# A change to a kernel

A Trainium2 kernel in Tile for eight cores. Each change is traced through the code before it is run; then its result is given, and at the end why.

## The inputs

From the reference program:

~~~python
kernel_name = 'mk_prb_d1_jaxref_r8_56cd9b'
~~~

The reference program's inputs, by name, type and shape, before any split over the cores:

~~~text
L0_attn_query: bfloat16 [16, 512, 128]
L0_attn_W_qkv: bfloat16 [384, 128]
L0_attn_b_qkv: bfloat16 [384]
L0_attn_W_out: bfloat16 [128, 128]
L0_attn_b_out: bfloat16 [128]
L0_attn_quantum_weights: bfloat16 [4, 8, 8]
L0_attn_photonic_phases: bfloat16 [16, 128]
L0_attn_entanglement_gates: bfloat16 [3, 8, 4]
L0_attn_superposition_logits: bfloat16 [4]
L0_ffn_Wg: bfloat16 [128, 8]
L0_ffn_W1: bfloat16 [8, 128, 512]
L0_ffn_b1: bfloat16 [8, 512]
L0_ffn_W2: bfloat16 [8, 512, 128]
L0_ffn_b2: bfloat16 [8, 128]
~~~

## The kernel

This version passes the check below.

~~~python
import math
import concourse.bass as bass
import concourse.tile as tile
from concourse import mybir
from concourse.libnrt import PhysicalAddress, get_dma_mask_from_physical, logical_to_physical_core_id
from concourse.masks import make_identity
F32 = mybir.dt.float32
BF16 = mybir.dt.bfloat16
U16 = mybir.dt.uint16
I32 = mybir.dt.int32
AF = mybir.ActivationFunctionType
OP = mybir.AluOpType
AX = mybir.AxisListType
PI = math.pi
def input_shard_spec():
    return {"L0_attn_query": (("core_a", "core_b", "hbm"), None, None)}
def kernel(tc: tile.TileContext, ins: dict, outs: list) -> None:
    nc = tc.nc
    v, s, g, t, sy = nc.vector, nc.scalar, nc.gpsimd, nc.tensor, nc.sync
    ins = {k: h[:] for k, h in ins.items()}
    x = ins["L0_attn_query"].flatten_outer_dims()
    out = outs[0][:].flatten_outer_dims()
    with (
        tc.tile_pool(name="con", bufs=1) as con,
        tc.tile_pool(name="wk", bufs=2) as wk,
        tc.tile_pool(name="hp", bufs=3, space=bass.MemoryType.PSUM) as hp,
        tc.tile_pool(name="fp", bufs=1, space=bass.MemoryType.PSUM) as fp,
        tc.tile_pool(name="ap", bufs=4, space=bass.MemoryType.PSUM) as ap,
    ):
        def C(shape, dt, name, tag=None):
            return con.tile(shape, dt, name=name, tag=tag or name)
        idf = C([128, 128], F32, "idf")
        make_identity(nc, idf[:])
        idb = C([128, 128], BF16, "idb")
        v.tensor_copy(idb[:], idf[:])
        xr = C([128, 8, 128], BF16, "xr")
        xv = x.rearrange("(r q) c -> r q c", q=8)
        for k in range(4):
            (sy if k % 2 == 0 else s).dma_start(out=xr[k * 32:k * 32 + 32], in_=xv[k * 32:k * 32 + 32])
        gt = C([128, 3, 8, 4], BF16, "gt")
        sy.dma_start(out=gt[:].rearrange("p a b c -> p (a b c)"),
                     in_=ins["L0_attn_entanglement_gates"].rearrange("a b c -> (a b c)").partition_broadcast(128))
        qwt = C([128, 4, 64], BF16, "qwt")
        sy.dma_start(out=qwt[:].rearrange("p a b -> p (a b)"),
                     in_=ins["L0_attn_quantum_weights"].rearrange("a b c -> (a b c)").partition_broadcast(128))
        ph = C([128, 1], BF16, "ph")
        pp = ins["L0_attn_photonic_phases"]
        sy.dma_start(out=ph[:], in_=bass.AP(pp.tensor, pp.offset, [[0, 8], [129, 16], [1, 1]]))
        wqkv = C([128, 3, 128], BF16, "wqkv")
        sy.dma_start(out=wqkv[:], in_=ins["L0_attn_W_qkv"].rearrange("(k p) c -> p k c", p=128))
        bq = C([1, 384], BF16, "bq")
        sy.dma_start(out=bq[:], in_=ins["L0_attn_b_qkv"].unsqueeze(0))
        wg16 = C([128, 8], BF16, "wg16")
        sy.dma_start(out=wg16[:], in_=ins["L0_ffn_Wg"])
        b1 = C([8, 512], BF16, "b1")
        sy.dma_start(out=b1[:], in_=ins["L0_ffn_b1"])
        b2 = C([9, 128], BF16, "b2")
        sy.dma_start(out=b2[0:8], in_=ins["L0_ffn_b2"])
        sy.dma_start(out=b2[8:9], in_=ins["L0_attn_b_out"].unsqueeze(0))
        sl = C([128, 4], BF16, "sl")
        sy.dma_start(out=sl[:], in_=ins["L0_attn_superposition_logits"].partition_broadcast(128))
        wout = C([128, 128], BF16, "wout")
        sy.dma_start(out=wout[:], in_=ins["L0_attn_W_out"])
        w1 = C([128, 8, 512], BF16, "w1")
        w1d = ins["L0_ffn_W1"].rearrange("e c h -> c e h")
        w2 = C([128, 8, 4, 128], BF16, "w2")
        w2d = ins["L0_ffn_W2"].rearrange("e (p b) c -> p e b c", b=4)
        for e in range(0, 8, 2):
            sy.dma_start(out=w1[:, e:e + 2, :], in_=w1d[:, e:e + 2, :])
            sy.dma_start(out=w2[:, e:e + 2], in_=w2d[:, e:e + 2])
        z0 = C([128, 1], F32, "z0")
        v.memset(z0[:], 0.0)
        z1 = C([128, 1], F32, "z1")
        s.activation(z1[:], z0[:], AF.Sqrt)
        eps = C([128, 1], F32, "eps")
        v.memset(eps[:], 1e-5)
        ones = C([128, 128], BF16, "ones")
        g.memset(ones[:], 1.0)
        mg = C([128, 4], F32, "mg")
        v.tensor_reduce(out=mg[:], in_=idf[:].rearrange("p (a g d) -> p g a d", a=2, g=4), axis=AX.XY, op=OP.add)
        mq = C([128, 8], F32, "mq")
        v.tensor_reduce(out=mq[:], in_=idf[:].rearrange("p (h q j) -> p q h j", h=2, q=8), axis=AX.XY, op=OP.add)
        md = C([128, 2], F32, "md")
        v.tensor_reduce(out=md[:], in_=idf[:].rearrange("p (a b d) -> p b a d", a=4, b=2), axis=AX.XY, op=OP.add)
        def rsqrt(dst, a, n, its=2):
            yy = wk.tile([128, n], F32, name="yy", tag="yy%d" % n, bufs=1)
            v.tensor_scalar(dst.bitcast(I32), a.bitcast(I32), 1, None, OP.logical_shift_right)
            v.tensor_scalar(dst.bitcast(I32), dst.bitcast(I32), -1.0, 1597463007.0, OP.mult, OP.add)
            for _ in range(its):
                v.tensor_tensor(yy[:], dst, dst, OP.mult)
                v.scalar_tensor_tensor(yy[:], yy[:], -0.5, a, OP.mult, OP.mult)
                v.scalar_tensor_tensor(dst, yy[:], 1.5, dst, OP.add, OP.mult)
        st = C([128, 8, 6], F32, "st")
        mv = C([128, 8, 2], F32, "mv")
        for b in range(8):
            v.bn_stats(st[:, b, :], xr[:, b, :])
        for b in range(8):
            v.bn_aggr(mv[:, b, :], st[:, b, :])
        rstd = C([128, 8], F32, "rstd")
        ve = C([128, 8], F32, "ve")
        s.activation(ve[:], mv[:, :, 1], AF.Sqrt, bias=eps[:])
        v.reciprocal(rstd[:], ve[:])
        nmr = C([128, 8], F32, "nmr")
        v.scalar_tensor_tensor(nmr[:], mv[:, :, 0], -1.0, rstd[:], OP.mult, OP.mult)
        xn = C([128, 8, 128], F32, "xn")
        for b in range(8):
            if b % 2 == 0:
                v.tensor_scalar(xn[:, b, :], xr[:, b, :], mv[:, b, 0:1], rstd[:, b:b + 1], OP.subtract, OP.mult)
            else:
                lni = s.activation(xn[:, b, :], xr[:, b, :], AF.Identity, bias=nmr[:, b:b + 1], scale=rstd[:, b:b + 1])
        wqkT = C([128, 256], BF16, "wqkT")
        wvT = C([128, 128], F32, "wvT")
        wps = ap.tile([128, 3, 128], BF16, name="wps", tag="a")
        for k in range(3):
            t.transpose(wps[:, k, :], wqkv[:, k, :], idb[:])
        s.copy(wqkT[:], wps[:, 0:2, :].rearrange("p a b -> p (a b)"))
        s.copy(wvT[:], wps[:, 2, :])
        wg = C([128, 8], F32, "wg")
        v.tensor_copy(wg[:], wg16[:])
        b1p = hp.tile([128, 42], BF16, name="b1p", tag="h")
        b1r = b1[:].rearrange("e (p b) -> e b p", b=4)
        for hb in range(4):
            t.transpose(b1p[:, hb * 8:hb * 8 + 8], b1r[:, hb, :], idb[0:8, 0:8])
        t.transpose(b1p[:, 32:41], b2[:], idb[0:9, 0:9])
        b1t = C([128, 41], F32, "b1t")
        v.tensor_copy(b1t[:], b1p[:, 0:41])
        b2t = C([128, 8], F32, "b2t")
        v.tensor_scalar(b2t[:], b1t[:, 32:40], b1t[:, 40:41], None, OP.add)
        xT32 = C([128, 1024], F32, "xT32")
        xT16 = C([128, 1024], BF16, "xT16")
        xg32 = xT32[:].rearrange("c (p g) -> c g p", g=8)
        xg16 = xT16[:].rearrange("c (p g) -> c g p", g=8)
        for hh in range(2):
            xp = ap.tile([128, 4, 128], F32, name="xp", tag="a")
            for b in range(4):
                t.transpose(xp[:, b, :], xn[:, hh * 4 + b, :], idf[:])
            xci = s.copy(xT16[:, hh * 512:hh * 512 + 512], xp[:].rearrange("p a b -> p (a b)"))
            v.tensor_copy(xT32[:, hh * 512:hh * 512 + 512], xp[:].rearrange("p a b -> p (a b)"))
        ang = C([128, 91], F32, "ang")
        phf = C([128, 1], F32, "phf")
        v.tensor_copy(phf[:], ph[:])
        hp2 = C([128, 3, 7], F32, "hp2")
        v.tensor_scalar_mul(hp2[:], gt[:, :, 0:7, 1], 0.5)
        ht2 = C([128, 3, 7], F32, "ht2")
        v.tensor_scalar_mul(ht2[:], gt[:, :, 0:7, 0], 0.5)
        dl = C([128, 2, 6], F32, "dl")
        v.tensor_tensor(dl[:], hp2[:, 0:2, 1:7], hp2[:, 1:3, 0:6], OP.subtract)
        for c in range(2):
            ph_c = -c * PI / 2
            v.tensor_scalar(ang[:, c * 7:c * 7 + 7], hp2[:, 0, :], -1.0, ph_c, OP.mult, OP.add)
            a7 = ang[:, 14:18].rearrange("p (k c) -> p k c", c=2)
            v.tensor_scalar(a7[:, :, c], hp2[:, 1:3, 6], -1.0, ph_c, OP.mult, OP.add)
            v.memset(ang[:, 18 + c:19 + c], ph_c)
            ad = ang[:, 20:44].rearrange("p (k c h) -> p k c h", k=2, c=2)
            v.tensor_scalar_add(ad[:, :, c, :], dl[:], ph_c)
            al = ang[:, 44:86].rearrange("p (c k i) -> p c k i", c=2, k=3)
            v.tensor_scalar_add(al[:, c], ht2[:], -(1 - 2 * c) * PI / 4)
        v.tensor_scalar(ang[:, 0:20], ang[:, 0:20], phf[:], None, OP.add)
        v.tensor_scalar_mul(ang[:, 86:87], phf[:], 2.0)
        v.tensor_scalar_add(ang[:, 87:91], qwt[:, :, 0], -PI / 2)
        rr = C([128, 91], F32, "rr")
        v.tensor_scalar_add(ang[:], ang[:], PI / 2)
        MG = 12582912.0
        v.tensor_scalar(rr[:], ang[:], 1.0 / (2 * PI), MG, OP.mult, OP.add)
        v.tensor_scalar_add(rr[:], rr[:], -MG)
        v.scalar_tensor_tensor(ang[:], rr[:], -2 * PI, ang[:], OP.mult, OP.add)
        PIF = 3.1415925
        v.tensor_scalar(ang[:], ang[:], PIF, -PIF, OP.min, OP.max)
        T = C([128, 91], F32, "T")
        with tc.issue_after(xci.ins):
            sin = s.activation(T[:], ang[:], AF.Sin)
        lam = C([128, 2, 3, 7], F32, "lam")
        v.tensor_scalar(lam[:].rearrange("p a b c -> p (a b c)"), T[:, 44:86], math.sqrt(2.0), -1.0, OP.mult, OP.add)
        le0 = C([128, 2, 7], F32, "le0")
        v.tensor_tensor(le0[:], lam[:, :, 0, :], T[:, 0:14].rearrange("p (c i) -> p c i", c=2), OP.mult)
        Td = T[:, 20:44].rearrange("p (k c h) -> p k c h", k=2, c=2)
        nsd = C([128, 2, 6], F32, "nsd")
        v.tensor_scalar_mul(nsd[:], Td[:, :, 1, :], -1.0)
        kap = C([128, 4], F32, "kap")
        v.tensor_tensor(kap[:], T[:, 87:91], T[:, 87:91], OP.mult)
        v.tensor_scalar(kap[:], kap[:], -0.0225, 0.0625, OP.mult, OP.add)
        lc = C([128, 4, 6], F32, "lc")
        for j, (c, co) in enumerate(((0, Td[:, 0, 0]), (1, Td[:, 0, 1]), (0, nsd[:, 0]), (1, Td[:, 0, 0]))):
            v.tensor_tensor(lc[:, j], co, lam[:, c, 1, 0:6], OP.mult)
        l7 = C([128, 2], F32, "l7")
        v.tensor_tensor(l7[:], lam[:, :, 1, 6], T[:, 14:16], OP.mult)
        dg = C([128, 46, 128], BF16, "dg", "qbd")
        def diag(h):
            cols = [Td[:, 0, 0, h:h + 1], Td[:, 0, 1, h:h + 1], nsd[:, 0, h:h + 1]] + [lc[:, j, h:h + 1] for j in range(4)]
            for j, col in enumerate(cols):
                g.tensor_scalar(dg[:, j * 6 + h, :], idb[:], col, 1.0, OP.mult, OP.mult)
        for h in range(5):
            diag(h)
        P2 = C([128, 2, 64], BF16, "P2")
        for c in range(2):
            v.tensor_tensor(P2[:, c], idb[:, 0:64], idb[:, 64:128], OP.add)
        cf = C([128, 27, 2], F32, "cf")
        v.tensor_copy(cf[:, 0:6, :].rearrange("p h c -> p c h"), Td[:, 1])
        v.tensor_copy(cf[:, 6:12, 0], nsd[:, 1])
        v.tensor_copy(cf[:, 6:12, 1], Td[:, 1, 0])
        v.tensor_copy(cf[:, 12:14, :], T[:, 16:20].rearrange("p (k c) -> p k c", c=2))
        for m in (0, 6):
            v.tensor_tensor(cf[:, 14 + m:20 + m, :].rearrange("p h c -> p c h"), cf[:, m:m + 6, :].rearrange("p h c -> p c h"),
                            lam[:, :, 2, 0:6], OP.mult)
        v.tensor_tensor(cf[:, 26, :], cf[:, 12, :], lam[:, :, 2, 6], OP.mult)
        rt = C([128, 27, 128], BF16, "rt", "D9")
        rt4 = rt[:].rearrange("p m (c x) -> p m c x", c=2)
        def regroup(eng, m0, m1):
            eng.tensor_tensor(rt4[:, m0:m1], P2[:].unsqueeze(1).to_broadcast([128, m1 - m0, 2, 64]),
                              cf[:, m0:m1, :].unsqueeze(3).to_broadcast([128, m1 - m0, 2, 64]), OP.mult)
        swp = C([128, 128], BF16, "swp")
        v.tensor_copy(swp[:, 0:64], idb[:, 64:128])
        v.tensor_scalar_mul(swp[:, 64:128], idb[:, 0:64], -1.0)
        qk16 = C([128, 16, 8, 16], BF16, "qk16", "Q4")
        sq = C([128, 8, 256], F32, "sq", "S16")
        ss = C([128, 8, 16], F32, "ss")
        nr = C([128, 8, 16], F32, "nr")
        pjs = []
        for pr in range(4):
            pj = ap.tile([128, 2, 256], F32, name="pj", tag="a")
            pjs.append(pj)
            t.matmul(pj[:], ones[0:1], bq[:, 0:256].unsqueeze(1).to_broadcast([1, 2, 256]), start=True, stop=False)
            for bb in range(2):
                ssm = t.matmul(pj[:, bb, :], xg16[:, pr * 2 + bb], wqkT[:], start=False, stop=(bb == 1))
            s.activation(sq[:, pr * 2:pr * 2 + 2, :], pj[:], AF.Square)
            ssr = v.tensor_reduce(out=ss[:, pr * 2:pr * 2 + 2, :],
                            in_=sq[:, pr * 2:pr * 2 + 2, :].rearrange("p b (h d) -> p b h d", d=16), axis=AX.X, op=OP.add)
        tmp = C([128, 8, 1024], BF16, "tmp")
        gate, last, pe_gate, gate_d, done = [sin], [sin], [ssm], [ssr], [None]
        units = [(0, 512, e) for e in range(8)] + [(512, 512, e) for e in range(7)]
        units += [(m0, 256, 7) for m0 in (512, 768)]
        def experts():
            def second(m0, w, e, hT):
                fo = fp.tile([128, 512], F32, name="fo", tag="f")
                for hb in range(4):
                    t.matmul(fo[:, 0:w], w2[:, e, hb, :], hT[:, hb, 0:w], start=(hb == 0), stop=(hb == 3))
                with tc.issue_after(gate_d[0].ins):
                    done[0] = v.scalar_tensor_tensor(tmp[:, e, m0:m0 + w], fo[:, 0:w], b2t[:, e:e + 1], cwB[:, e, m0:m0 + w], OP.add, OP.mult)
            prev = None
            for m0, w, e in units:
                w1r = w1[:, e, :].rearrange("c (p b) -> c b p", b=4)
                hT = wk.tile([128, 4, 512], BF16, name="hT", bufs=3)
                with tc.issue_after(gate[0].ins), tc.issue_after(pe_gate[0].ins):
                    for hb in range(4):
                        hps = hp.tile([128, 512], F32, name="hps", tag="h")
                        t.matmul(hps[:, 0:w], w1r[:, hb, :], xT16[:, m0:m0 + w], start=True, stop=True)
                        last[0] = s.activation(hT[:, hb, 0:w], hps[:, 0:w], AF.Gelu, bias=b1t[:, hb * 8 + e:hb * 8 + e + 1])
                yield
                if prev:
                    second(*prev)
                prev = (m0, w, e, hT)
                yield
            second(*prev)
        ffn = experts()
        def pump(n=1):
            for _ in range(int(2 * n)):
                next(ffn, None)
        pump()
        gps = fp.tile([128, 8, 8], F32, name="gps", tag="f")
        for q in range(8):
            t.matmul(gps[:, q, :], xT32[:, q * 128:q * 128 + 128], wg[:], start=True, stop=True)
        vn = C([128, 8, 128], F32, "vn")
        sqv = C([128, 8, 128], F32, "sqv")
        ssv = C([128, 8, 8], F32, "ssv")
        nrv = C([128, 8, 8], F32, "nrv")
        def project_v(hh):
            pv = hp.tile([128, 4, 128], F32, name="pv", tag="h")
            t.matmul(pv[:], ones[0:1], bq[:, 256:384].unsqueeze(1).to_broadcast([1, 4, 128]), start=True, stop=False)
            for b in range(4):
                t.matmul(pv[:, b, :], xg32[:, hh * 4 + b], wvT[:], start=False, stop=(b == 3))
            s.copy(vn[:, hh * 4:hh * 4 + 4, :], pv[:])
            s.activation(sqv[:, hh * 4:hh * 4 + 4, :], pv[:], AF.Square)
        project_v(0)
        ssf = ss[:].rearrange("p a b -> p (a b)")
        v.tensor_scalar_max(ssf, ssf, 1e-24)
        rsqrt(nr[:].rearrange("p a b -> p (a b)"), ssf, 128)
        for pr in range(4):
            qkm = v.tensor_tensor(qk16[:, :, pr * 2:pr * 2 + 2, :].rearrange("p h b d -> p b h d"),
                            pjs[pr][:].rearrange("p b (h d) -> p b h d", d=16),
                            nr[:, pr * 2:pr * 2 + 2, :].unsqueeze(3).to_broadcast([128, 2, 16, 16]), OP.mult)
        X = C([128, 8, 2, 128], BF16, "X", "xn")
        X2 = C([128, 7, 256], BF16, "X2")
        for hh in range(2):
            xp2 = ap.tile([128, 4, 2, 128], BF16, name="xp2", tag="a")
            for h4 in range(4):
                h = hh * 4 + h4
                for w in range(2):
                    xpi = t.transpose(xp2[:, h4, w, :], qk16[:, w * 8 + h].rearrange("p g d -> p (g d)"), idb[:])
            xi = v.tensor_copy(X[:, hh * 4:hh * 4 + 4], xp2[:])
            n = 4 - hh
            x2i = s.activation(X2[:, hh * 4:hh * 4 + n, :], xp2[:, 0:n].rearrange("p a b c -> p a (b c)"), AF.Square)
        gate[0], pe_gate[0] = x2i, xpi
        with tc.issue_after(xi.ins):
            gs = C([128, 8, 8], F32, "gs")
            v.tensor_copy(gs[:], gps[:])
            m1 = C([128, 8], F32, "m1")
            m2 = C([128, 8], F32, "m2")
            v.tensor_reduce(out=m1[:], in_=gs[:], axis=AX.X, op=OP.max)
            eq = C([128, 8, 8], F32, "eq")
            v.tensor_tensor(eq[:], gs[:], m1[:].unsqueeze(2).to_broadcast([128, 8, 8]), OP.is_equal)
            v.scalar_tensor_tensor(gs[:], eq[:], -1e30, gs[:], OP.mult, OP.add)
            v.tensor_reduce(out=m2[:], in_=gs[:], axis=AX.X, op=OP.max)
            eq2 = C([128, 8, 8], F32, "eq2")
            v.tensor_tensor(eq2[:], gs[:], m2[:].unsqueeze(2).to_broadcast([128, 8, 8]), OP.is_equal)
            v.tensor_tensor(m1[:], m1[:], m2[:], OP.subtract)
            s.activation(m1[:], m1[:], AF.Tanh, scale=0.5)
            v.tensor_scalar(m1[:], m1[:], 0.5, 0.5, OP.mult, OP.add)
            v.tensor_scalar(m2[:], m1[:], -1.0, 1.0, OP.mult, OP.add)
            cw = C([128, 8, 8], F32, "cw")
            cwq = cw[:].rearrange("p e q -> p q e")
            v.tensor_tensor(eq[:], eq[:], m1[:].unsqueeze(2).to_broadcast([128, 8, 8]), OP.mult)
            v.tensor_tensor(eq2[:], eq2[:], m2[:].unsqueeze(2).to_broadcast([128, 8, 8]), OP.mult)
            cwi = v.tensor_tensor(cwq, eq[:], eq2[:], OP.add)
            cwp = fp.tile([64, 128], F32, name="cwp", tag="f")
            t.transpose(cwp[:], cw[:].rearrange("p e q -> p (e q)"), idf[:])
            cwT = C([64, 128], BF16, "cwT")
            s.copy(cwT[:], cwp[:])
            cwd = tc.dram_tile([64, 128], BF16, name="cwd")
            sy.dma_start(out=cwd[:, :], in_=cwT[:])
            cwB = C([128, 8, 1024], BF16, "cwB", "S16")
            for e in range(0, 8, 2):
                sy.dma_start(out=cwB[:, e:e + 2].rearrange("p e m -> p (e m)"),
                             in_=cwd[e * 8:e * 8 + 16, :].rearrange("a b -> (a b)").partition_broadcast(128))
        with tc.issue_after(xpi.ins), tc.issue_after(x2i.ins):
            project_v(1)
        pump(2)
        Y3 = C([128, 3, 2, 8, 128], BF16, "Y3")
        Xf = X[:].rearrange("p h w q -> p h (w q)")
        groups = ((0, 4), (4, 7))
        def group_tiles(name, n):
            return [wk.tile([128, n, h1 - h0, 256], BF16, name="%s%d" % (name, gi), bufs=1) for gi, (h0, h1) in enumerate(groups)]
        F = group_tiles("F", 2)
        Y = wk.tile([128, 2, 7, 256], BF16, name="Y")
        for gi, (h0, h1) in enumerate(groups):
            for c in range(2):
                for i in range(h0, h1):
                    fi = (v, g)[c].tensor_scalar(F[gi][:, c, i - h0, :], X2[:, i, :], le0[:, c, i:i + 1],
                                            T[:, c * 7 + i:c * 7 + i + 1], OP.mult, OP.add)
            for c in range(2):
                y0i = v.tensor_tensor(Y[:, c, h0:h1], F[gi][:, c], Xf[:, h0 + 1:h1 + 1, :], OP.mult)
        with tc.issue_after(y0i.ins):
            for hh in range(2):
                v.tensor_reduce(out=ssv[:, hh * 4:hh * 4 + 4, :],
                                in_=sqv[:, hh * 4:hh * 4 + 4, :].rearrange("p b (h d) -> p b h d", d=16), axis=AX.X, op=OP.add)
            ssvf = ssv[:].rearrange("p a b -> p (a b)")
            v.tensor_scalar_max(ssvf, ssvf, 1e-24)
            rsqrt(nrv[:].rearrange("p a b -> p (a b)"), ssvf, 64)
        sg = C([128, 8, 16], F32, "sg")
        vs = C([128, 8, 8, 16], BF16, "vs")
        with tc.issue_after(fi.ins):
            diag(5)
            for c in range(2):
                g.tensor_scalar(dg[:, 42 + c, :], idb[:], T[:, 14 + c:15 + c], 1.0, OP.mult, OP.mult)
                g.tensor_scalar(dg[:, 44 + c, :], idb[:], l7[:, c:c + 1], 1.0, OP.mult, OP.mult)
            regroup(g, 0, 27)
        for k in range(2):
            S2 = group_tiles("S2", 2)
            F = group_tiles("F", 2)
            ct = group_tiles("ct", 1)
            for gi, h0, h1 in ((0, 0, 2), (0, 2, 4), (1, 4, 7)):
                o = gi * 4
                s.activation(S2[gi][:, :, h0 - o:h1 - o, :].rearrange("p c h n -> p c (h n)"),
                             Y[:, :, h0:h1, :].rearrange("p c h n -> p c (h n)"), AF.Square)
                cth = ct[gi][:, 0, h0 - o:h1 - o]
                v.tensor_tensor(cth, S2[gi][:, 0, h0 - o:h1 - o], S2[gi][:, 1, h0 - o:h1 - o], OP.add)
                n = min(h1, 6) - h0
                for c in range(2):
                    v.tensor_tensor(F[gi][:, c, h0 - o:h0 - o + n], cth[:, 0:n], Y[:, c, h0 + 1:h0 + n + 1, :], OP.mult)
                if h1 == 7:
                    v.tensor_tensor(F[gi][:, 0, 2, :], cth[:, 2], Xf[:, 7, :], OP.mult)
            if k == 1:
                for hh in range(2):
                    b4 = slice(hh * 4, hh * 4 + 4)
                    with tc.issue_after(fi.ins):
                        g.tensor_tensor(vn[:, b4].rearrange("p b (h d) -> p b h d", d=16),
                                        vn[:, b4].rearrange("p b (h d) -> p b h d", d=16),
                                        nrv[:, b4].unsqueeze(3).to_broadcast([128, 4, 8, 16]), OP.mult)
                    v.tensor_reduce(out=sg[:, b4], in_=vn[:, b4].rearrange("p b (h d) -> p b d h", d=16), axis=AX.X, op=OP.add)
                    v.tensor_scalar(sg[:, b4], sg[:, b4], 0.0, 2.0, OP.is_ge, OP.mult)
                    v.tensor_scalar_add(sg[:, b4], sg[:, b4], -1.0)
                    g.tensor_tensor(vs[:, :, b4].rearrange("p h g d -> p g h d"),
                                    vn[:, b4].rearrange("p g (h d) -> p g h d", d=16),
                                    sg[:, b4].unsqueeze(2).to_broadcast([128, 4, 8, 16]), OP.mult)
            Yn = wk.tile([128, 2, 7, 256], BF16, name="Y") if k == 0 else None
            pump()
            if k == 0:
                for h in range(7):
                    z = ap.tile([128, 2, 256], F32, name="z", tag="a")
                    for c in range(2):
                        if h == 6:
                            mm = [(42 + c, Xf[:, 7, :]), (44 + c, F[1][:, 0, 2, :])]
                        else:
                            Fh = F[h // 4][:, :, h % 4, :]
                            mm = [(c * 6 + h, Y[:, 0, h + 1, :]), ((12, 0)[c] + h, Y[:, 1, h + 1, :]),
                                  (18 + c * 6 + h, Fh[:, 0]), (30 + c * 6 + h, Fh[:, 1])]
                        for j, (m, rhs) in enumerate(mm):
                            t.matmul(z[:, c, :], dg[:, m, :], rhs, start=(j == 0), stop=(j == len(mm) - 1))
                    (v.tensor_copy, s.copy)[h % 2](Yn[:, :, h, :], z[:])
                qbd = C([128, 2, 4, 8, 128], BF16, "qbd")
            else:
                def transpose_v():
                    VL = C([128, 8, 2, 8, 8], BF16, "VL")
                    vp = ap.tile([128, 8, 128], BF16, name="vp", tag="a")
                    for h in range(8):
                        t.transpose(vp[:, h, :], vs[:, h].rearrange("p g d -> p (g d)"), idb[:])
                    vpr = vp[:].rearrange("p j (q x hf) -> p hf x q j", q=8, hf=2)
                    for hf in range(2):
                        s.copy(VL[:, :, hf], vpr[:, hf])
                    VT = C([128, 8, 128], BF16, "VT", "Q4")
                    vp2 = ap.tile([128, 8, 128], BF16, name="vp2", tag="a")
                    for k in range(8):
                        t.transpose(vp2[:, k, :], VL[:, k].rearrange("p a b c -> p (a b c)"), idb[:])
                    v.tensor_copy(VT[:], vp2[:])
                    Vb = C([128, 64, 8, 16], BF16, "Vb")
                    for q in range(8):
                        g.tensor_scalar(Vb[:, :, q, :], VT[:].rearrange("p a (b d) -> p (a b) d", d=16), mq[:, q:q + 1], 1.0,
                                        OP.mult, OP.mult)
                    return Vb
                for h0 in (0, 2, 4, 6):
                    gi, o = h0 // 4, h0 % 4
                    zs = [ap.tile([128, 2, 2, 128], F32, name="z", tag="a") for gh in range(2)]
                    for i in range(2):
                        h = h0 + i
                        if h == 7:
                            mm = [(13, Xf[:, 7, :])]
                        elif h == 6:
                            mm = [(12, Xf[:, 7, :]), (26, F[gi][:, 0, 2, :])]
                        else:
                            mm = [(c * 6 + h, Y[:, c, h + 1, :]) for c in range(2)]
                            mm += [(14 + c * 6 + h, F[gi][:, c, o + i, :]) for c in range(2)]
                        for j, (m, rhs) in enumerate(mm):
                            for gh in range(2):
                                lo = slice(gh * 64, gh * 64 + 64)
                                t.matmul(zs[gh][:, i].rearrange("p w q -> p (w q)"), rt[lo, m, :], rhs[lo],
                                         start=(j == 0), stop=(j == len(mm) - 1))
                    for gh in range(2):
                        (s.copy, v.tensor_copy)[gh](Y3[:, 0:2, gh, h0:h0 + 2, :].rearrange("p w h q -> p h w q"), zs[gh][:])
                    if h0 == 4:
                        Vb = transpose_v()
                    if o == 2:
                        hs = slice(h0 - 2, h0 + 2)
                        for gh in range(2):
                            kp = ap.tile([128, 512], F32, name="kp", tag="a")
                            t.matmul(kp[:], swp[:], Y3[:, 1, gh, hs, :], start=True, stop=True)
                            s.copy(Y3[:, 2, gh, hs, :], kp[:].rearrange("p (h q) -> p h q", h=4))
                        for g4 in (3, 0, 1, 2):
                            if g4 == 3 and h0 == 2:
                                g.tensor_scalar(qbd[:, :, g4, hs], Y3[:, 0, :, hs, :], mg[:, g4:g4 + 1], 1.0, OP.mult, OP.mult)
                            else:
                                v.tensor_scalar(qbd[:, :, g4, hs], Y3[:, 0, :, hs, :], mg[:, g4:g4 + 1], None, OP.mult)
            Y = Yn
            if k == 1:
                pump(2)
        wor = C([128, 8, 128], BF16, "wor")
        wor8 = C([128, 8, 8, 16], BF16, "wor8")
        v.tensor_copy(wor8[:], wout[:].rearrange("o (i d) -> o i d", d=16).unsqueeze(2).to_broadcast([128, 8, 8, 16]))
        for hh in range(2):
            wops = ap.tile([128, 4, 128], F32, name="wops", tag="a")
            for i4 in range(4):
                i = hh * 4 + i4
                t.matmul(wops[:, i4, :], wor8[:, i].rearrange("o q d -> o (q d)"), idb[:], start=True, stop=True)
            v.tensor_scalar(wor[:, hh * 4:hh * 4 + 4], wops[:], T[:, 86:87], None, OP.mult)
        slm = C([128, 1], F32, "slm")
        v.tensor_reduce(out=slm[:], in_=sl[:], axis=AX.X, op=OP.max)
        sup = C([128, 4], F32, "sup")
        v.tensor_scalar(sup[:], sl[:], slm[:], None, OP.subtract)
        e6 = C([128, 4], F32, "e6")
        sm = C([128, 1], F32, "sm")
        e12 = C([128, 1], F32, "e12")
        v.memset(e12[:], 1e-12)
        def shifted(sb):
            sqs = sqss[sb]
            A = wk.tile([128, 32, 8], F32, name="A", bufs=2)
            sqv = sqs[:].rearrange("p g a b c -> p (g a) b c")
            v.tensor_tensor(A[:], sqv[:, :, 0, :], sqv[:, :, 1, :], OP.add)
            mx = wk.tile([128, 32], F32, name="mx", bufs=2)
            v.tensor_reduce(out=mx[:], in_=A[:], axis=AX.X, op=OP.max)
            return A, v.tensor_tensor(A[:], A[:], mx[:].unsqueeze(2).to_broadcast([128, 32, 8]), OP.subtract)
        def expo(sb, A, after):
            E_ = wk.tile([128, 4, 32, 8], F32, name="E_", tag="Y")
            with tc.issue_after(after.ins):
                for c in range(4):
                    ei = s.activation(E_[:, c], A[:], AF.Exp, scale=kap[:, c:c + 1])
                if sb == 0:
                    with tc.issue_after(ei.ins):
                        ei = s.activation(sup[:], sup[:], AF.Exp)
            return E_, ei
        def normed(E_, after):
            Z = wk.tile([128, 128], F32, name="Z", bufs=2)
            Ev = E_[:].rearrange("p c n j -> p (c n) j")
            with tc.issue_after(after.ins):
                v.tensor_reduce(out=Z[:], in_=Ev, axis=AX.X, op=OP.add)
                v.reciprocal(Z[:], Z[:])
                n = v.tensor_tensor(Ev, Ev, Z[:].unsqueeze(2).to_broadcast([128, 128, 8]), OP.mult)
            return Ev, n
        def root(Ev, after):
            w16 = wk.tile([128, 4, 2, 128], BF16, name="w16", bufs=2)
            with tc.issue_after(after.ins):
                r = s.activation(w16[:].rearrange("p a b c -> p (a b c)"), Ev.rearrange("p a b -> p (a b)"), AF.Sqrt, bias=e12[:])
            w16s.append(w16)
            return r
        sqss, sqas, w16s = [], [], []
        for sb in range(2):
            sqs = C([128, 2, 16, 2, 8], F32, "sqs%d" % sb, ("X2", "sqv")[sb])
            sqss.append(sqs)
            sps = [ap.tile([128, 16, 16], F32, name="sp%d" % gh, tag="a") for gh in range(2)]
            for col in range(16):
                if col == 0:
                    pump()
                hf, q = col // 8, col % 8
                for gh in range(2):
                    for tt in range(4):
                        p = q * 16 + sb * 8 + tt * 2 + hf
                        sl_ = t.matmul(sps[gh][tt * 32:tt * 32 + 32, col, :], qbd[:, gh, :, :, p].rearrange("p a b -> p (a b)"),
                                       Y3[:, 1:3, gh, :, p], start=True, stop=True)
            for gh in range(2):
                sqa = s.activation(sqs[:, gh].rearrange("p a b c -> p (a b c)"), sps[gh][:].rearrange("p a b -> p (a b)"), AF.Square)
            sqas.append(sqa)
        A0, a0 = shifted(0)
        E0, ei = expo(0, A0, sqas[0])
        A1, a1 = shifted(1)
        E1, ei = expo(1, A1, ei)
        Ev0, n0 = normed(E0, a1)
        Ev1, n1 = normed(E1, n0)
        with tc.issue_after(n0.ins):
            v.tensor_reduce(out=sm[:], in_=sup[:], axis=AX.X, op=OP.add)
            v.reciprocal(sm[:], sm[:])
            v.tensor_scalar(sup[:], sup[:], sm[:], None, OP.mult)
            v.tensor_scalar_mul(e6[:], sup[:], 1e-6)
        r0 = root(Ev0, ei)
        gate[0] = root(Ev1, r0)
        wob = C([128, 8, 2, 128], BF16, "wob", "qbd")
        for q in range(2):
            g.tensor_scalar(wob[:, :, q, :], wor[:], md[:, q:q + 1], 1.0, OP.mult, OP.mult)
        acc = C([128, 2, 512], F32, "acc", "sqv")
        def presum(n, k):
            cols = slice(n * 512, n * 512 + 512)
            for e in range(1, k):
                g.tensor_tensor(acc[:, n] if e < k - 1 else tmp[:, 0, cols], acc[:, n] if e > 1 else tmp[:, 0, cols], tmp[:, e, cols], OP.add)
        presum(0, 8)
        am = C([128, 4, 2, 512], BF16, "am", "D9")
        Wbs = []
        def bounded(sb, part):
            Wi = Wbs[sb][:].rearrange("p c t f u -> p c (t f u)").bitcast(U16)
            amb = am[:, :, sb]
            ami = amb.bitcast(U16)
            if part == 0:
                v.tensor_scalar(ami, Wi, 0x7FFF, None, OP.bitwise_and)
                v.tensor_scalar(Wi, Wi, 0x8000, None, OP.bitwise_and)
                for c in range(4):
                    v.tensor_scalar(amb[:, c], amb[:, c], e6[:, c:c + 1], sup[:, c:c + 1], OP.max, OP.min)
            else:
                with tc.issue_after(done[0].ins):
                    v.tensor_tensor(ami, ami, Wi, OP.bitwise_or)
                    v.tensor_tensor(amb[:, 0:2], amb[:, 0:2], amb[:, 2:4], OP.add)
                    v.tensor_tensor(amb[:, 0], amb[:, 0], amb[:, 1], OP.add)
        for sb in range(2):
            pump()
            w16 = w16s[sb]
            wT = C([128, 4, 2, 128], BF16, "wT%d" % sb, ("xn", "vn")[sb])
            wp = ap.tile([128, 4, 2, 128], BF16, name="wp", tag="a")
            for c in range(4):
                for gh in range(2):
                    t.transpose(wp[:, c, gh, :], w16[:, c, gh, :], idb[:])
            for c in range(4):
                v.tensor_scalar(wT[:, c], wp[:, c], sup[:, c:c + 1], None, OP.mult)
            Wb = wk.tile([128, 4, 4, 2, 64], BF16, name="Wb", tag=("F0", "S20")[sb], bufs=1)
            for th in range(2):
                wvs = [ap.tile([128, 4, 2, 8, 8], F32, name="wv%d" % hf, tag="a") for hf in range(2)]
                for t2 in range(2):
                    for gg in range(8):
                        for hf in range(2):
                            lo = hf * 64
                            tt = th * 2 + t2
                            o = tt * 32 + (gg % 4) * 8
                            t.matmul(wvs[hf][:, :, t2, gg, :],
                                     Vb[lo:lo + 64, (sb * 4 + tt) * 8 + gg].rearrange("p a b -> p (a b)"),
                                     wT[lo:lo + 64, :, gg // 4, o:o + 8], start=True, stop=True)
                for hf in range(2):
                    (v.tensor_copy, s.copy)[sb](Wb[:, :, th * 2:th * 2 + 2, hf, :], wvs[hf][:].rearrange("p c t g i -> p c t (g i)"))
            Wbs.append(Wb)
            if sb == 0:
                bounded(0, 0)
                pump(0.5)
                bounded(0, 1)
        pump(0.5)
        bounded(1, 0)
        pump()
        bounded(1, 1)
        outr = out.rearrange("(k r q) c -> r k q c", k=8, q=8)
        yo = [C([128, w], BF16, "yo%d" % n) for n, w in enumerate((512, 256, 256))]
        ev = [C([128, 8, 512], BF16, "ev0", "Vb"), C([128, 8, 256], BF16, "ev1", "Y3"), wk.tile([128, 8, 256], BF16, name="ev2", tag="F0", bufs=1)]
        with tc.collective(replica_groups=[list(range(8))], shared_outs=[e_[:] for e_ in ev], sems=3) as cc:
            ms = am[:, 0].rearrange("p s (r i) -> p (s r) i", i=8)
            def begin(P):
                yp = ap.tile([128, 2, 128], F32, name="yp", tag="a")
                t.matmul(yp[:], idb[:], xr[:, P * 2:P * 2 + 2, :], start=True, stop=False)
                return yp
            def add(P, e, stop=False):
                for q2 in range(2):
                    m = (P * 2 + q2) * 128
                    t.matmul(yps[P][:, q2, :], tmp[:, e, m:m + 128], idb[:], start=False, stop=(stop and q2 == 1))
            def attend(Ps, stop=False):
                for i in range(8):
                    for P in Ps:
                        lo = slice(P * 32, P * 32 + 32)
                        t.matmul(yps[P][:], ms[lo, :, i], wob[lo, i], start=False, stop=(stop and i == 7))
            def send_ready(P):
                y = yo[max(P - 1, 0)]
                src = yps[P][:].rearrange("p q c -> p (q c)")
                if P < 2:
                    (v.tensor_copy, s.copy)[P](y[:, P * 256:P * 256 + 256], src)
                else:
                    v.tensor_copy(y[:, 0:128], src[:, 0:128])
                    s.copy(y[:, 128:256], src[:, 128:256])
            yps = [begin(P) for P in range(4)]
            add(0, 0)
            add(1, 0)
            pump()
            presum(1, 5)
            pump(0.5)
            attend((0, 1), True)
            pump(0.5)
            for P in range(2):
                send_ready(P)
            add(2, 0)
            add(3, 0)
            for e in (5, 6):
                pump()
                add(2, e)
                add(3, e)
            attend((2, 3))
            for _ in ffn:
                pass
            for P in (2, 3):
                add(P, 7, True)
                send_ready(P)
            for arm in tc.SwitchCoreId([mybir.EngineType.Pool, mybir.EngineType.SP]):
                rank = arm.logical % 8
                root = PhysicalAddress.from_phys(logical_to_physical_core_id(arm.logical - rank, arm.node_id_4) % 128,
                                                 node_id=arm.node_id_4)
                for n in range(3):
                    cc.remote_dma(ev[n][:, rank, :], yo[n][:], remote_sem=cc.sems[n], pid=root.pnc, routing_id=root.rid,
                                  dma_engine_mask=get_dma_mask_from_physical(arm.pa.phys, root.phys))
                if rank == 0:
                    for n in range(3):
                        peers = [PhysicalAddress.from_phys(logical_to_physical_core_id(arm.logical + r, arm.node_id_4) % 128,
                                                           node_id=arm.node_id_4) for r in range(8)]
                        inc = sum(get_dma_mask_from_physical(p.phys, root.phys).bit_count() for p in peers)
                        cc.wait_inc(cc.sems[n], inc, acquire=[ev[n][:]])
                        q0, q1 = ((0, 4), (4, 6), (6, 8))[n]
                        sy.dma_start(out=outr[:, :, q0:q1, :], in_=ev[n][:].rearrange("r k (q c) -> r k q c", c=128))
~~~

## The check

Each version is built for the chip and then run in the instruction-level simulator with its race detector on. The run must end, and the outputs must be finite and agree with the reference within bounds. A version can fail by a data race, a semaphore race, a deadlock, NaN or inf, wrong values, a read of memory that it has not written, or a refusal by the build. The simulator fills memory that was never written with NaN and refuses most reads of bytes that still belong to an earlier tile. Tile gives a tile its slot at its first write; tiles of one tag take their slots in the order in which the code first writes them, while other ready work may be reordered; a deadlock over slots is found when the kernel is built.

## Change 1, to the kernel above

~~~diff
--- before.py
+++ after.py
@@ -554,8 +554,8 @@
                     v.tensor_tensor(ami, ami, Wi, OP.bitwise_or)
                     v.tensor_tensor(amb[:, 0:2], amb[:, 0:2], amb[:, 2:4], OP.add)
                     v.tensor_tensor(amb[:, 0], amb[:, 0], amb[:, 1], OP.add)
-        for sb in range(2):
-            pump()
+        wTs, wTi = [], [None]
+        def weigh(sb):
             w16 = w16s[sb]
             wT = C([128, 4, 2, 128], BF16, "wT%d" % sb, ("xn", "vn")[sb])
             wp = ap.tile([128, 4, 2, 128], BF16, name="wp", tag="a")
@@ -563,26 +563,35 @@
                 for gh in range(2):
                     t.transpose(wp[:, c, gh, :], w16[:, c, gh, :], idb[:])
             for c in range(4):
-                v.tensor_scalar(wT[:, c], wp[:, c], sup[:, c:c + 1], None, OP.mult)
-            Wb = wk.tile([128, 4, 4, 2, 64], BF16, name="Wb", tag=("F0", "S20")[sb], bufs=1)
-            for th in range(2):
-                wvs = [ap.tile([128, 4, 2, 8, 8], F32, name="wv%d" % hf, tag="a") for hf in range(2)]
-                for t2 in range(2):
-                    for gg in range(8):
-                        for hf in range(2):
-                            lo = hf * 64
-                            tt = th * 2 + t2
-                            o = tt * 32 + (gg % 4) * 8
-                            t.matmul(wvs[hf][:, :, t2, gg, :],
-                                     Vb[lo:lo + 64, (sb * 4 + tt) * 8 + gg].rearrange("p a b -> p (a b)"),
-                                     wT[lo:lo + 64, :, gg // 4, o:o + 8], start=True, stop=True)
-                for hf in range(2):
-                    (v.tensor_copy, s.copy)[sb](Wb[:, :, th * 2:th * 2 + 2, hf, :], wvs[hf][:].rearrange("p c t g i -> p c t (g i)"))
-            Wbs.append(Wb)
-            if sb == 0:
-                bounded(0, 0)
-                pump(0.5)
-                bounded(0, 1)
+                wTi[0] = v.tensor_scalar(wT[:, c], wp[:, c], sup[:, c:c + 1], None, OP.mult)
+            wTs.append(wT)
+            Wbs.append(wk.tile([128, 4, 4, 2, 64], BF16, name="Wb", tag=("F0", "S20")[sb], bufs=1))
+        def average(sb, th):
+            wvs = [ap.tile([128, 4, 2, 8, 8], F32, name="wv%d" % hf, tag="a") for hf in range(2)]
+            for t2 in range(2):
+                for gg in range(8):
+                    for hf in range(2):
+                        lo = hf * 64
+                        tt = th * 2 + t2
+                        o = tt * 32 + (gg % 4) * 8
+                        t.matmul(wvs[hf][:, :, t2, gg, :],
+                                 Vb[lo:lo + 64, (sb * 4 + tt) * 8 + gg].rearrange("p a b -> p (a b)"),
+                                 wTs[sb][lo:lo + 64, :, gg // 4, o:o + 8], start=True, stop=True)
+            for hf in range(2):
+                (v.tensor_copy, s.copy)[sb](Wbs[sb][:, :, th * 2:th * 2 + 2, hf, :], wvs[hf][:].rearrange("p c t g i -> p c t (g i)"))
+        pump(0.5)
+        weigh(0)
+        average(0, 0)
+        weigh(1)
+        average(0, 1)
+        pump()
+        with tc.issue_after(wTi[0].ins):
+            bounded(0, 0)
+        average(1, 0)
+        pump(0.5)
+        average(1, 1)
+        pump(0.5)
+        bounded(0, 1)
         pump(0.5)
         bounded(1, 0)
         pump()
~~~

### Trace

**Step 1. The diff, hunk by hunk.**
- Hunk 1 removes `for sb in range(2): pump()` and adds `wTs, wTi = [], [None]` and `def weigh(sb)`. It touches `wT%d` (tags `xn`, `vn`) and `wp` (PSUM tag `a`).
- Hunk 2 keeps the result of the `wT` multiply in `wTi[0]`, appends `wT` and `Wb` (tags `F0`, `S20`), and moves the averaging into `average(sb, th)`, with two `wvs` tiles of tag `a` per call.
- It then orders the calls anew: `weigh(0)`, `average(0,0)`, `weigh(1)`, `average(0,1)`, `bounded(0,0)` under `issue_after(wTi[0].ins)`, `average(1,0)`, `average(1,1)`, `bounded(0,1)`, then the unchanged tail. Pumps are spread between them.

**Step 2. Names and indices.** `weigh` reads `w16s[sb]`; `r0 = root(Ev0, ei)` and `gate[0] = root(Ev1, r0)` have appended both. `weigh(0)` then `weigh(1)` append in order, so `wTs[0]`, `wTs[1]`, `Wbs[0]`, `Wbs[1]` match their `sb`. `average(0,0)` runs after `weigh(0)`; `average(1,0)` after `weigh(1)`. The variables `lo`, `tt`, `o`, `c`, `gh` are local to the functions. `Vb` was bound by `Vb = transpose_v()` at `h0 == 4` of `k == 1`. The `.ins` of a vector `tensor_scalar` result is already used through `fi.ins`. No name is unbound.

**Step 3. Does the number of expert half-steps change?** `pump(n)` makes `int(2 * n)` steps. The old block made 2 + 1 + 2, then 1 and 2 in the tail: 8. The new one makes 1 (before `weigh(0)`), 2, 1, 1, then 1 and 2 in the tail: 8. The total agrees.

Before the block the steps are 2 + 4 + 2 + 2 + 4 + 2 + 2 = 18. Step 2i+1 starts unit i, and step 2i+2 runs `second` of unit i−1. So 18 steps start units 0 to 8 and finish units 0 to 7, which are all eight experts of columns 0 to 511. `presum(0, 8)` reads exactly those and is not moved. New steps: 19 starts unit 9; 20 and 21 finish unit 8 and start unit 10; 22 finishes 9; 23 starts 11; 24 finishes 10; 25 and 26 start 12 and finish 11. Later `pump()` makes 27 and 28, finishing unit 12, so `presum(1, 5)` finds experts 0 to 4 of columns 512 to 1023 written. An unwritten `tmp` is ruled out.

**Step 4. Does splitting at a half step leave `prev` in a bad state?** The generator suspends between the Gelu part and `second`. At step 19, `prev` holds unit 8 and its `hT`; at most `hT` of units 8 and 9 are live, and three buffers exist. After step 21, unit 9 is pending, unit 10 has its `hT`, and unit 8 is read. After step 23 units 10 and 11 are pending. Three slots suffice.

**Step 5. PSUM tag `a`, four slots.** `wp` is 4·2·128·2 = 2048 bytes, and one `wv` is 4·2·8·8·4 = 2048 bytes: a bank each. First-write order is wp0, wv0 and wv1 of (0,0), wp1, then the pairs of (0,1), (1,0), (1,1), then four `yp`.

First trip: wp0, wv0, wv1 and wp1 can hold all four slots together. The pair of (0,1) needs two releases. wp0 is freed by the four `wT0` multiplies, and a `wv` of (0,0) by its `v.tensor_copy`. Neither sits behind wp1 in data. wp1 is freed by the `wT1` multiplies, which need only wp1 and `sup`.

Middle trip, (1,0): it needs slots freed by wp1 and by the copies of (0,0) or (0,1), all vector work without dependence on (1,0). Last trip, (1,1): likewise, with scalar copies of (1,0) among the releasers. The `yp` follow after those copies. Every release precedes its claimant in the code, so the order closes no cycle.

**Step 6. Does the new gate make a cycle?** `issue_after(wTi[0].ins)` puts the vector instructions of `bounded(0,0)` behind the `c = 3` multiply of `weigh(1)`. At that point `wTi[0]` holds the second call's value, traced earlier. That multiply waits for the wp1 transposes, hence for `root(Ev1, r0)`, whose chain runs back through `Ev1`, `n0` and `a1`. None of these reads `am` or `Wb`. wp1 needs a fourth slot, free once the `sps` and `wops` banks have been read by their own Squares and multiplies. No edge points back.

**Step 7. The gate on `done[0]`.** `bounded(0,1)` now sees `done[0]` of unit 10, where it saw unit 8. Unit 10's `second` needs `fo` (one slot, freed by unit 9's `done`), `hT`, `b2t` and `cwB`. Its Gelus wait for `gate[0]`, the Sqrt of `root(Ev1, r0)`, and for `hps` slots freed by earlier Gelus. Nothing there waits for `bounded`. The later wait costs time only.

**Step 8. SBUF slots taken earlier.** `wT1` takes `vn`, now written before `average(0,1)`. The last readers of `vn` are the `vs` multiply on gpsimd and the `sg` reduce, in `k == 1`. `transpose_v` consumes `vs` before `Vb`, so they lie well before. `wT0` takes `xn` from `X`, whose last readers are the `Xf[:, 7, :]` matmuls.

`Wb` is requested in `weigh` but gets its slot at the first copy. `F0` was last read by the `k == 1` matmuls, `S20` by the `cth` adds. `ev2`, also `F0`, is first written in the collective; the last reader of `Wbs[0]` is `bounded(0,1)`, traced before it. The release is reachable.

**Step 9. Are the halves of `Wb` complete when read?** `bounded(0,0)` reads all of `Wbs[0]`; copies for `th` 0 and 1 are traced before it. `bounded(1,0)` follows `average(1,1)`. `bounded(0,1)` follows `bounded(0,0)` on the same `am[:, :, 0]`, and the two `sb` regions are disjoint. `Wi` keeps only the sign after part 0, and nothing overwrites it before part 1. The values match the old order.

**Step 10. PSUM banks under interleaving.** In `average`, `lo = hf * 64` gives two row tiles, and each writes its own `wvs[hf]`. The Trainium skill's PSUM page says different row tiles may not access one bank at the same time; separate tiles keep them apart. wp1 transposes between the averages have their own bank. Every matmul is `start=True, stop=True`, so cleared bits of neighbouring columns lose no sum. The engines' accesses to one tile are ordered by its tracked dependences.

**Step 11. Operands.** `tensor_scalar`, the matmul slices and the copies are word for word the earlier operands, with `wTs[sb]` and `Wbs[sb]` in place of the local names. `bitcast(U16)` views are unchanged, and tile shapes add no bytes.

**Step 12. Weighing.** The change is a reordering with the same pump total and one new vector gate. The riskiest access is wp1's early claim on the fourth `a` slot, ahead of (0,1); it is closed by `wTi[0] = v.tensor_scalar(wT[:, c], wp[:, c], ...)`, which frees it without waiting for any later averaging. A pass is forecast, with a small residual risk of a slot deadlock in the builder.

Verdict before the run: it passes the check (chance of passing: 94 in 100).

### Result

The version passed the check.

## Why change 1 passed

A near version read memory that it had not written, or went out of bounds:

~~~text
concourse.bass_interp.WorkerFailure: Worker process crashed during simulation: 1 (exit code 1), 2 (exit code 1), 3 (exit code 1), 4 (exit code 1), 5 (exit code 1), 6 (exit code 1), 7 (exit code 1), 8 (exit code 1)
Worker 1 raised RuntimeError: Attempt to read data for sbuf tensor tmp_360 (id: 63) accessed memory that's uninitialized
(The other workers' errors are in this exception's `raised`, and on stderr.)
~~~

From that version to this one:

~~~diff
--- before.py
+++ after.py
@@ -580,4 +580,5 @@
             for hf in range(2):
                 (v.tensor_copy, s.copy)[sb](Wbs[sb][:, :, th * 2:th * 2 + 2, hf, :], wvs[hf][:].rearrange("p c t g i -> p c t (g i)"))
+        pump(0.5)
         weigh(0)
         average(0, 0)
~~~

The place most easily broken is the half-step count ahead of `presum(1, 5)`, which reads `tmp[:, 0]` to `tmp[:, 4]` in columns 512 to 1023, the results of units 8 to 12. In `experts()`, step 2i+1 starts unit i and step 2i+2 runs `second` of unit i−1, whose `scalar_tensor_tensor` writes `tmp`. So unit 12 is written at step 28. Before the block 18 steps are made; the block with its tail makes 1 + 2 + 1 + 1 + 1 + 2 = 8, as before the change; the collective's first `pump()` makes steps 27 and 28. `presum(1, 5)` stands after it in the code.

The near version differs only by lacking `pump(0.5)` before `weigh(0)`. There the block ends at step 25, and the collective's `pump()` makes 26 and 27: unit 11 is written and unit 13 started, but unit 12 is not written when `presum(1, 5)` is traced. The message names `tmp` as uninitialized but neither reader nor slice. By the count the slice is `tmp[:, 4, 512:1024]`, the only one read before its write is traced: step 28 writes it just after `presum(1, 5)`, and the later `add` calls for experts 5 and 6 find units 13 and 14 written at steps 30 and 32.

The rule comes from the code and the message: Tile orders a read after writes traced before it, so a write traced later cannot supply it.

On a chip. No chip run of this version is shown, and a pass in the simulator leaves that open.

The trace in hindsight. Step 3 decided it: its 18, its 8 and "27 and 28, finishing unit 12" all recount correctly, and the near version's run confirms that this count carries the result. Step 7 is false in "`bounded(0,1)` now sees `done[0]` of unit 10": at that call 23 steps are made, step 22 finished unit 9, and step 24 finishes unit 10 later, so it sees unit 9. Its conclusion still holds, since no part of unit 9 waits for `bounded`. Step 2 is false in a detail: the last `fi` is assigned with `c = 1`, so `fi.ins` belongs to a gpsimd `tensor_scalar`, not a vector one; the vector results whose `.ins` the kernel already uses are such as `xi` and `y0i`, and nothing in the result turns on it. Step 12 named wp1's slot as the riskiest access; the near version broke at the count instead. The pass settles the slot doubt of steps 5 and 6 for the build.

To carry over. When work is handed out by a step-counted generator and the calls are redistributed, recount the half-steps up to every consumer that relies on them, since losing one can leave the last tile slice unwritten at its read.
